# A change to a kernel

A Trainium2 kernel in Tile. Each change is traced through the code before it is run; then its result is given, and at the end why.

## The reference

~~~python
import numpy as np
import jax
import jax.numpy as jnp
def _softmax(x, axis=-1):
    return jax.nn.softmax(x, axis=axis)
def _gelu(x):
    return jax.nn.gelu(x, approximate=True)
def _silu(x):
    return jax.nn.silu(x)
def _sigmoid(x):
    return jax.nn.sigmoid(x)
def _layernorm(x, axis=-1, eps=1e-05):
    m = jnp.mean(x, axis=axis, keepdims=True)
    v = jnp.var(x, axis=axis, keepdims=True)
    return (x - m) / jnp.sqrt(v + eps)
def _scatter_add(tgt, idx, src, axis=0):
    return tgt.at[idx].add(src)
def _segment_sum(src, seg, n):
    return jax.ops.segment_sum(src, seg, n)
kernel_name = 'mk_cond_resid_d1_seqx_r2_4806c4'
def setup_inputs(seed: int=0):
    np.random.seed(seed)
    _w = jnp.asarray
    def _rec_inputs():
        import jax
        import jax.numpy as jnp
        _rk = jax.random.key(seed)
        x = 0.000341 + 1 * jax.random.normal(jax.random.fold_in(_rk, 1), (4, 1024, 512), jnp.float32)
        _lenS = 1024 - jax.random.randint(jax.random.fold_in(_rk, 7), (4,), 0, max(1, 1024 // 4) + 1, jnp.int32)
        _lenS2 = 1024 - jax.random.randint(jax.random.fold_in(_rk, 8), (4,), 0, max(1, 1024 // 4) + 1, jnp.int32)
        cond_512 = -0.003599 + 1.01223 * jax.random.normal(jax.random.fold_in(_rk, 11), (4, 256), jnp.float32)
        return (x, cond_512)
    x, cond_512 = _rec_inputs()
    def _L0_cond_setup():
        import jax, jax.numpy as jnp
        import numpy as np
        B, L, D = (8, 1024, 512)
        key = jax.random.key(seed)
        k0, k1, k2, k3 = jax.random.split(key, 4)
        hidden0 = jax.random.normal(k0, (B, D // 2), dtype=jnp.float32)
        hidden1 = jax.random.normal(k1, (B, D // 2), dtype=jnp.float32)
        x = jax.random.normal(k2, (B, L, D), dtype=jnp.float32)
        W = jax.random.normal(k3, (3 * D, D), dtype=jnp.float32) * (1.0 / np.sqrt(3 * D))
        b = jnp.zeros((D,), dtype=jnp.float32)
        return {'hidden0': hidden0, 'hidden1': hidden1, 'x': x, 'W': W, 'b': b}
    _L0_cond_all = _L0_cond_setup()
    _L0_cond_in = {k: v for k, v in _L0_cond_all.items() if k in ('W', 'b')}
    del _L0_cond_all
    return {'x': x, 'cond_512': cond_512, 'L0_cond_W': _L0_cond_in['W'], 'L0_cond_b': _L0_cond_in['b']}
def reference(x, cond_512, L0_cond_W, L0_cond_b):
    import jax
    import jax.numpy as jnp
    def _L0_cond_ref(hidden0, hidden1, x, W, b):
        import jax, jax.numpy as jnp
        import numpy as np
        B, L, D = (8, 1024, 512)
        hidden = jnp.concatenate([hidden0, hidden1], axis=-1)
        x_mean = jnp.mean(x, axis=1, keepdims=True)
        ones_L = jnp.ones((1, L, 1), dtype=x.dtype)
        fused = jnp.concatenate([x, x_mean * ones_L, hidden[:, None, :] * ones_L], axis=-1)
        relation = jax.nn.relu(jnp.einsum('bld,do->blo', fused, W) + b)
        return relation
    x = x + _L0_cond_ref(cond_512, cond_512, x, L0_cond_W, L0_cond_b)
    return x
_drawn_inputs = setup_inputs
def setup_inputs(seed=0):
    import zlib
    import numpy as np
    out = dict(_drawn_inputs(seed))
    spreads = {'L0_cond_b': (0.0, 0.1)}
    factors = {}
    for name, (base, spread) in spreads.items():
        noise = np.random.default_rng([zlib.crc32(name.encode()), seed]).standard_normal(out[name].shape)
        drawn = base * np.exp(spread * noise) if base else spread * noise
        out[name] = jnp.asarray(drawn.astype(out[name].dtype))
    for name, factor in factors.items():
        out[name] = (out[name] * factor).astype(out[name].dtype)
    return out
~~~

## The kernel

This version passes the check below.

~~~python
from contextlib import ExitStack
import random
import concourse.bass as bass
import concourse.tile as tile
from concourse import mybir
from concourse.masks import make_identity
from concourse._compat import with_exitstack
F32 = mybir.dt.float32
F32R = mybir.dt.float32r
BF16 = mybir.dt.bfloat16
AF = mybir.ActivationFunctionType
ALU = mybir.AluOpType
AX = mybir.AxisListType
PSUM = bass.MemoryType.PSUM
class Plan:
    HAND = 0.06
    PATIENCE = 0.08
    IDLE = 4.0
    ISSUE, LAND = 1.0, 0.8
    LAG, LAG_FROM, LAG_TO = 1.0, 28.0, 60.0
    LANES = 8
    CASES = ({"stretch": 1.1, "jitter": 0.15, "late": 0.8}, {"jitter": 0.1, "late": -0.6})
    FREE = {"pe": 3.0, "sp": 0.75, "act": 2.25, "dve": 1.3, "pool": 3.5}
    def __init__(self):
        self.tasks = {}
    def add(self, key, options, deps, emit, due=None, pipe=None, soft=()):
        assert key not in self.tasks, key
        self.tasks[key] = (options, list(deps), emit, due, pipe, list(soft))
    def prepare(self):
        keys = list(self.tasks)
        number = {k: n for n, k in enumerate(keys)}
        self.keys = keys
        self.options = [
            [(e.rstrip("!"), e == "pool" or e.endswith("!"), *t) for e, t in self.tasks[k][0].items()] for k in keys
        ]
        self.deps = [[number[d] for d in self.tasks[k][1]] for k in keys]
        self.soft = [[number[d] for d in self.tasks[k][5]] for k in keys]
        self.pipe = [self.tasks[k][4] for k in keys]
        self.users = [[] for _ in keys]
        later = [[] for _ in keys]
        for n in range(len(keys)):
            for d in self.deps[n]:
                self.users[d].append(n)
            for d in self.soft[n]:
                later[d].append(n)
        self.next = [u + v for u, v in zip(self.users, later)]
        self.left = [len(d) + len(v) for d, v in zip(self.deps, self.soft)]
        order, left = [], list(self.left)
        ready = [n for n, v in enumerate(left) if not v]
        while ready:
            n = ready.pop()
            order.append(n)
            for u in self.next[n]:
                left[u] -= 1
                if not left[u]:
                    ready.append(u)
        assert len(order) == len(keys), [keys[n] for n, v in enumerate(left) if v][:10]
        self.due = [0.0] * len(keys)
        for n in reversed(order):
            due, pipe = self.tasks[keys[n]][3], self.pipe[n]
            took = min(o[3] for o in self.options[n]) + (self.ISSUE + self.LAND + pipe if pipe else 0.0)
            v = [self.due[u] - took - self.HAND for u in self.users[n]] + [self.due[u] - 0.01 for u in later[n]]
            self.due[n] = min(v + ([due] if due is not None else []) or [1e3])
    def schedule(self, rank, weight=0.5, lean=None, jitter=0.0, stretch=1.0, late=0.0, order=None):
        rng = random.Random(1)
        free, pipe_free, landed = dict(self.FREE), 0.0, []
        lock, other = {"dve": 0.0, "pool": 0.0}, {"dve": "pool", "pool": "dve"}
        N = len(self.keys)
        left, end, by = list(self.left), [0.0] * N, [None] * N
        cause, last, last_pipe = [None] * N, {}, None
        ready, log = {}, []
        deps, hand = self.deps, self.HAND
        def arrival(n):
            found = []
            for o in self.options[n]:
                t, e = 0.0, o[0]
                for d in deps[n]:
                    v = end[d] if by[d] == e else end[d] + hand
                    if v > t:
                        t = v
                found.append((t, *o))
            return found
        if order is None:
            for n, v in enumerate(left):
                if not v:
                    ready[n] = arrival(n)
        for step in range(N):
            if order is None:
                could, first = [], None
                for n, found in ready.items():
                    best = None
                    for k, (t, e, locked, occ, lat) in enumerate(found):
                        s = free[e]
                        if t > s:
                            s = t
                        if locked and lock[other[e]] > s:
                            s = lock[other[e]]
                        v = s + lat + (lean[n] if k and lean else 0.0)
                        if best is None or v < best[0]:
                            best = (v, s, e, locked, occ, t, s + lat)
                    c = (best[1], rank[n], n, best)
                    could.append(c)
                    if first is None or c < first:
                        first = c
                engine = first[3][2]
                until = first[0] + max(self.PATIENCE, weight * first[3][4])
                s, _, n, (_, _, e, locked, occ, t, done) = min(
                    (c for c in could if c[3][2] == engine and c[0] <= until),
                    key=lambda c: (c[1] + self.IDLE * (c[0] - first[0]), c[0]),
                )
                del ready[n]
            else:
                e, n = order[step]
                t, e, locked, occ, lat = next(o for o in arrival(n) if o[1] == e)
                s = max(t, free[e], lock[other[e]] if locked else 0.0)
                more = 1.0 + jitter * rng.random() if e != "pe" else 1.0
                occ *= more
                done = s + lat * more
            free[e] = s + occ
            if locked:
                lock[e] = s + occ
            cause[n] = ("engine", last.get(e)) if s > t + 1e-6 else (
                "dep", max(deps[n], key=lambda d: end[d] + (hand if by[d] != e else 0.0)) if deps[n] else None)
            last[e] = n
            log.append((s, e, n))
            by[n] = e
            if self.pipe[n] is not None:
                if len(landed) >= self.LANES and landed[-self.LANES] > s:
                    s = landed[-self.LANES]
                    free[e] = s + occ
                    cause[n] = ("pipe", last_pipe)
                held = self.pipe[n] * stretch + (late if last_pipe is None else 0.0)
                if pipe_free > s + self.ISSUE and last_pipe is not None:
                    cause[n] = ("pipe", last_pipe)
                pipe_free = max(s + self.ISSUE, pipe_free) + held
                last_pipe = n
                done = pipe_free + self.LAND + (self.LAG if self.LAG_FROM < pipe_free < self.LAG_TO else 0.0)
                landed.append(done)
                by[n] = "dma"
            end[n] = done
            if order is None:
                for u in self.next[n]:
                    left[u] -= 1
                    if not left[u]:
                        ready[u] = arrival(u)
        self.end, self.cause, self.by = end, cause, by
        return max(end), log
    def search(self, rounds, seed=0, weight=0.5):
        rng = random.Random(seed)
        def state(rank, lean):
            makespan, log = self.schedule(rank, weight, lean)
            kept = self.end, self.cause, self.by
            order = [(e, n) for _, e, n in log]
            late = [self.schedule(None, order=order, **case)[0] for case in self.CASES]
            return [(makespan + sum(late)) / (1 + len(late)), rank, lean, log, *kept, makespan]
        now = found = state(list(self.due), [0.0] * len(self.due))
        for turn in range(rounds):
            heat = 0.25 * (1.0 - turn / rounds)
            rank, lean, end, cause, by = list(now[1]), list(now[2]), now[4], now[5], now[6]
            if rng.random() < 0.5:
                n = max(range(len(end)), key=lambda n: end[n])
                far, share = rng.choice((0.3, 1.0, 3.0)), rng.choice((0.1, 0.4, 0.8))
                while n is not None:
                    why, d = cause[n]
                    if why != "dep" and by[n] != "pe" and rng.random() < share:
                        rank[n] -= far * rng.random()
                        if d is not None and rng.random() < 0.3:
                            rank[d] += far * rng.random()
                    n = d
            else:
                far, share = rng.choice((0.5, 1.5, 4.0)), rng.choice((0.01, 0.05, 0.2))
                a = rng.uniform(0.0, 90.0)
                b = a + rng.choice((10.0, 30.0, 100.0))
                for n in range(len(rank)):
                    if a < end[n] < b and rng.random() < share:
                        rank[n] += far * rng.uniform(-1, 1)
                        if len(self.options[n]) > 1 and rng.random() < 0.5:
                            lean[n] = rng.choice((-1.5, -0.5, 0.0, 0.5, 1.5))
            new = state(rank, lean)
            if new[0] <= now[0] + heat * rng.random():
                now = new
                if new[0] < found[0]:
                    found = new
        return found[0], found[3], found[7]
@with_exitstack
def kernel_body(
    ctx: ExitStack,
    tc: tile.TileContext,
    x: bass.AP,
    cond: bass.AP,
    W: bass.AP,
    b: bass.AP,
    out: bass.AP,
):
    nc = tc.nc
    B, L, D = x.shape
    H = cond.shape[1]
    P = 128
    Q = 32
    NQ = P // Q
    J = D // P
    KH = H // P
    NK = L // P
    NT = B * NK
    LAST = NT - 1
    HALF = D // 2
    G = 4
    S_BUFS = 14
    O_BANKS = 5
    Z_BUFS = 3
    X_BUFS = 5
    O_BUFS = 12
    N_WARM = 5
    PARK = 8
    ALONE = NT - 2
    FOLD = (1,2,3)
    FINE = 4
    ROUNDS, SEED, WEIGHT = 2500, 1, 0.5
    const = ctx.enter_context(tc.tile_pool(name="const", bufs=1))
    xpool = ctx.enter_context(tc.tile_pool(name="xpool", bufs=X_BUFS))
    zpool = ctx.enter_context(tc.tile_pool(name="zpool", bufs=Z_BUFS))
    spool = ctx.enter_context(tc.tile_pool(name="spool", bufs=S_BUFS))
    small = ctx.enter_context(tc.tile_pool(name="small", bufs=2))
    opool = ctx.enter_context(tc.tile_pool(name="opool", bufs=O_BUFS))
    ps_o = ctx.enter_context(tc.tile_pool(name="ps_o", bufs=O_BANKS, space=PSUM))
    ps_x = ctx.enter_context(tc.tile_pool(name="ps_x", bufs=2, space=PSUM))
    ps_b = ctx.enter_context(tc.tile_pool(name="ps_b", bufs=1, space=PSUM))
    ctx.enter_context(tc.manual_schedule())
    plan = Plan()
    nc_of = {"pe": nc.tensor, "dve": nc.vector, "act": nc.scalar, "pool": nc.gpsimd, "sp": nc.sync}
    xv = x.rearrange("r (k p) d -> r p k d", p=P)
    ov = out.rearrange("r (k p) d -> r p k d", p=P)
    zv = x.rearrange("r (n t) (i d) -> r i t n d", t=Q, i=NQ)
    Wv = W.rearrange("(s p j) o -> s p j o", p=P, j=J)
    warm = const.tile([P, 512], BF16, name="warm")
    nc.vector.memset(warm, 0.0)
    one = const.tile([P, 1], F32, name="one")
    nc.vector.memset(one, 1.0)
    table_warm = const.tile([P, 1], F32, name="table_warm")
    nc.scalar.activation(table_warm, one, AF.Relu)
    ident = const.tile([P, P], F32, name="ident")
    make_identity(nc, ident)
    sums = const.tile([P, B, J, 4], F32, name="sums")
    nc.vector.memset(sums, 0.0)
    pw = ps_b.tile([P, 512], F32, tag="b", name="pw")
    def fill():
        nc.tensor.matmul(pw, lhsT=warm[:, :P], rhs=warm, start=True, stop=True)
    for _ in range(N_WARM):
        fill()
    b_sb = const.tile([P, D], F32, name="b_sb")
    nc.gpsimd.memset(b_sb, 0.0)
    ones32 = const.tile([P, P], F32, name="ones32")
    nc.gpsimd.memset(ones32, 1.0 / L)
    ones = const.tile([P, P], F32R, name="ones")
    nc.gpsimd.tensor_copy(ones, ones32)
    units = [(0, 0, 1), (0, 1, 1), (0, 2, 2), (0, 4, 4)]
    units += [(r, k, G) for r in range(1, B) for k in range(0, NK, G)]
    BY_PE = (0, 1, 2, 3)
    unit_of = {(r, k0 + i): u for u, (r, k0, n) in enumerate(units) for i in range(n)}
    first_tile = [r * NK + k0 for r, k0, n in units]
    units_of_row = [[u for u, v in enumerate(units) if v[0] == r] for r in range(B)]
    by_z = [u for u in range(len(units)) if u not in BY_PE]
    pieces = []
    for u, (r, k0, n) in enumerate(units):
        pieces += [(u, tuple(range(J)))] if n == 1 else [(u, (j,)) for j in range(J)]
    piece_of = {(u, j): c for c, (u, js) in enumerate(pieces) for j in js}
    def in_sbuf(c):
        u, js = pieces[c]
        return u not in BY_PE and js[0] % 2 == 1
    def made(t, j):
        if t < FINE:
            return [("product", t, j, n) for n in range(3)]
        return [("product", t, j)] + ([("product", t, j, "right")] if t == LAST else [])
    xs, zs, w_src = {}, {}, {}
    w_mean = const.tile([P, J, D], F32, name="w_mean")
    c_sb = const.tile([B, H], F32, name="c_sb")
    def load_x(g, i=0, n=G):
        r, k = divmod(g * G, NK)
        if not i:
            xs[g] = xpool.tile([P, G, D], F32, tag="x", name=f"x{g}")
        nc.sync.dma_start(out=xs[g][:, i : i + n], in_=xv[r, :, k + i : k + i + n, :])
    def x_tile(t):
        return xs[t // G][:, t % G, :]
    def x_here(t):
        return ("x", 0, min(t, 2)) if t < G else ("x", t // G, 0)
    def load_z(u, i):
        r, k0, n = units[u]
        if not i:
            zs[u] = zpool.tile([P, G * NQ, P], F32, tag="z", name=f"z{u}")
        i = (0, 2, 1, 3)[i]
        nc.sync.dma_start(
            out=zs[u][i * Q : (i + 1) * Q, : n * NQ],
            in_=zv[r, i, :, k0 * NQ : (k0 + n) * NQ, :],
        )
    def load_w(j):
        if not j:
            w_src["x"] = xpool.tile([P, J, D], F32, tag="x", name="w_x")
        nc.sync.dma_start(out=w_src["x"][:, j, :], in_=Wv[0, :, j])
    def load_cond():
        w_src["cond"] = xpool.tile([P, 2, KH, D], F32, tag="x", name="w_cond")
        nc.sync.dma_start(
            out=w_src["cond"], in_=W[2 * D : 3 * D].rearrange("(s h p) o -> p s h o", p=P, h=KH)
        )
    SP = {"sp": (0.42, 0.42)}
    MB = 2.66
    first_loads = [
        (("x", 0, 0), 0.8, lambda e: load_x(0, 0, 1)),
        (("w", 0), 1.5, lambda e: load_w(0)),
        (("x", 0, 1), 1.0, lambda e: load_x(0, 1, 1)),
        (("w", 1), 0.9, lambda e: load_w(1)),
        (("w", 2), 0.7, lambda e: load_w(2)),
        (("w", 3), 0.7, lambda e: load_w(3)),
        (("x", 0, 2), 1.6, lambda e: load_x(0, 2, 2)),
        (("c",), 0.05, lambda e: nc.sync.dma_start(out=c_sb, in_=cond)),
        (("b",), 0.05, lambda e: nc.sync.dma_start(out=b_sb[0:1, :], in_=b.rearrange("(o d) -> o d", o=1))),
        (("x", 1, 0), MB, lambda e: load_x(1)),
    ]
    chain = []
    for key, cost, emit in first_loads:
        plan.add(key, SP, [], emit, pipe=cost, soft=chain)
        chain = [key]
    after_first = chain
    plan.add(("w_cond",), SP, [], lambda e: load_cond(), pipe=3.1, soft=[("z", by_z[0], NQ - 1)])
    plan.add(("w_mean",), SP, [], lambda e: nc.sync.dma_start(out=w_mean, in_=Wv[1]), pipe=3.1, soft=[("w_cond",)])
    chain = after_first
    for n, u in enumerate(by_z):
        for i in range(NQ):
            deps = []
            if n >= Z_BUFS:
                deps = [("turn", c) for c in range(len(pieces)) if pieces[c][0] == by_z[n - Z_BUFS]]
            plan.add(("z", u, i), SP, deps, lambda e, u=u, i=i: load_z(u, i), pipe=MB / 2 * units[u][2] / G,
                     soft=chain)
            chain = [("z", u, i)] + ([("w_mean",)] if not n and i == NQ - 1 else [])
    x_slots = [0, "w", "cond"] + list(range(1, NT // G))
    chain = [("w_mean",)]
    for n, g in list(enumerate(x_slots))[4:]:
        deps = []
        if n >= X_BUFS:
            v = x_slots[n - X_BUFS]
            deps = ([("w_hi", j) for j in range(J)] + [("w_lo", j) for j in range(J)] if v == "w" else
                    [("add_cond", k) for k in range(KH)] if v == "cond" else
                    [("finished", v * G + i) for i in range(G)])
        plan.add(("x", g, 0), SP, deps, lambda e, g=g: load_x(g), pipe=MB, soft=chain)
        chain = [("x", g, 0)]
    w_hi = const.tile([P, J, D], F32R, name="w_hi")
    w_lo = const.tile([P, J, D], F32R, name="w_lo")
    def split_w_hi(e, j):
        if e == "act":
            nc.scalar.activation(w_hi[:, j, :], w_src["x"][:, j, :], AF.Copy)
        else:
            nc.vector.tensor_copy(w_hi[:, j, :], w_src["x"][:, j, :])
    def split_w_lo(e, j):
        nc_of[e].tensor_tensor(
            w_lo[:, j, :], w_src["x"][:, j, :], w_hi[:, j, :].bitcast(F32), ALU.subtract
        )
    for j in range(J):
        plan.add(("w_hi", j), {"act": (0.54, 0.63), "dve!": (0.37, 0.43)}, [("w", j)],
                 lambda e, j=j: split_w_hi(e, j))
        plan.add(("w_lo", j), {"dve!": (0.6, 0.69)}, [("w_hi", j)],
                 lambda e, j=j: split_w_lo(e, j))
    hi, lo, xT = {}, {}, {}
    def turn(c):
        u, js = pieces[c]
        n = units[u][2]
        if in_sbuf(c):
            v = xT[c] = spool.tile([P, G * P], F32, tag="xs", bufs=2, name=f"xT{c}")
        else:
            v = xT[c] = ps_x.tile([P, G * P], F32, tag="x", name=f"xT{c}")
        if u in BY_PE:
            for i in range(n):
                x_t = x_tile(first_tile[u] + i).rearrange("p (a j) -> p j a", j=J)
                for m, j in enumerate(js):
                    nc.tensor.transpose(v[:, (m * n + i) * P : (m * n + i + 1) * P], x_t[:, j], ident)
        else:
            nc.vector.transpose(
                v[:, : n * P].rearrange("p (n t) -> p n t", t=Q),
                zs[u].rearrange("p n (a j) -> p n j a", j=J)[:, : n * NQ, js[0], :],
            )
    def split_hi(c):
        u, js = pieces[c]
        r, m = units[u][0], units[u][2] * len(js) * P
        s = units_of_row[r].index(u)
        hi[c] = spool.tile([P, G * P], F32R, tag="hi", name=f"hi{c}")
        lo[c] = spool.tile([P, G * P], F32R, tag="lo", name=f"lo{c}")
        nc.scalar.activation(
            hi[c][:, :m], xT[c][:, :m], AF.Copy,
            accum_out=sums[:, r, js[0], s : s + 1] if units[u][2] > 1 else None,
        )
    def add_up(c):
        u, js = pieces[c]
        r = units[u][0]
        s = units_of_row[r].index(u)
        v = xT[c][:, : len(js) * P].rearrange("p (j t) -> p j t", t=P)
        nc.vector.tensor_reduce(sums[:, r, js[0] : js[-1] + 1, s], v, AX.X, ALU.add)
    def split_lo(e, c):
        u, js = pieces[c]
        m = units[u][2] * len(js) * P
        nc_of[e].tensor_tensor(
            lo[c][:, :m], xT[c][:, :m], hi[c][:, :m].bitcast(F32), ALU.subtract
        )
    kinds = {True: [], False: []}
    for c, (u, js) in enumerate(pieces):
        r, k0, n = units[u]
        whole = n == 1
        deps = ([x_here(t) for t in range(first_tile[u], first_tile[u] + n)]
                if u in BY_PE else [("z", u, i) for i in range(NQ)])
        same = kinds[in_sbuf(c)]
        if len(same) >= 2:
            deps.append(("lo", same[-2]))
            if units[pieces[same[-2]][0]][2] == 1:
                deps.append(("sum", same[-2]))
        same.append(c)
        w = n * len(js)
        plan.add(("turn", c), {"pe": (0.12 * w, 0.12 * w + 0.17)} if u in BY_PE else {"dve": (1.1, 1.13)}, deps,
                 lambda e, c=c: turn(c), soft=[("turn", c - 1)] if c else [])
        deps = [("turn", c)]
        if c >= S_BUFS:
            v, js_v = pieces[c - S_BUFS]
            deps += [d for i in range(units[v][2]) for j in js_v for d in made(first_tile[v] + i, j)]
        a = 0.07 + 0.1055 * w + (0.0 if whole else 0.2) + (0.05 if in_sbuf(c) else 0.0)
        plan.add(("hi", c), {"act": (a, a + 0.09)}, deps,
                 lambda e, c=c: split_hi(c), soft=[("hi", c - 1)] if c else [])
        a = 0.13 + 0.12 * w
        plan.add(("lo", c), {"pool": (1.25, 1.3)} if in_sbuf(c) else {"dve": (a, a + 0.06)}, [("hi", c)],
                 lambda e, c=c: split_lo(e, c), soft=[("w_lo", 0)] if c == 1 else [])
        if whole:
            plan.add(("sum", c), {"dve": (0.09 + 0.14 * w, 0.14 + 0.14 * w)}, [("turn", c)], lambda e, c=c: add_up(c),
                     soft=[("w_lo", 0)])
    wc = const.tile([P, KH, D], F32, name="wc")
    cT = const.tile([P, KH, B], F32, name="cT")
    acc, halves, his, los, totals, biases, pbs = {}, {}, {}, {}, {}, {}, {}
    def turn_cond():
        pbs["c"] = ps_b.tile([P, 512], F32, tag="b", name="pt")
        for h in range(KH):
            nc.tensor.transpose(
                pbs["c"][:, h * B : (h + 1) * B], c_sb[:, h * P : (h + 1) * P], ident[:B, :B]
            )
    def copy_cond():
        nc.vector.tensor_scalar(
            cT, pbs["c"][:, : KH * B].rearrange("p (h b) -> p h b", h=KH), float(L), None, ALU.mult
        )
    def add_cond(k):
        nc.gpsimd.tensor_tensor(wc[:, k], w_src["cond"][:, 0, k], w_src["cond"][:, 1, k], ALU.add)
    def cond_term(r, k):
        nc.vector.scalar_tensor_tensor(acc[r], wc[:, k], cT[:, k, r : r + 1], acc[r], ALU.mult, ALU.add)
    def total(r):
        totals[r] = small.tile([P, J], F32, tag="tot", name=f"tot{r}")
        nc.vector.tensor_reduce(totals[r], sums[:, r], AX.X, ALU.add)
    def acc_start(r):
        acc[r] = ps_b.tile([P, D], F32, tag="b", name=f"acc{r}")
        nc.scalar.activation(acc[r], b_sb, AF.Copy, scale=float(L))
    def mean_term(r, j):
        nc.vector.scalar_tensor_tensor(
            acc[r], w_mean[:, j, :], totals[r][:, j : j + 1], acc[r], ALU.mult, ALU.add
        )
    def acc_hi(r):
        his[r] = small.tile([P, D], F32R, tag="acc_hi", bufs=1, name=f"acc_hi{r}")
        nc.scalar.activation(his[r], acc[r], AF.Copy)
    def acc_lo(r):
        los[r] = small.tile([P, D], F32R, tag="acc_lo", bufs=1, name=f"acc_lo{r}")
        nc.vector.tensor_tensor(los[r], acc[r], his[r].bitcast(F32), ALU.subtract)
    def half(r):
        halves[r] = small.tile([P // 2, D], F32, tag="half", bufs=1, name=f"half{r}")
        nc.scalar.activation(halves[r], acc[r][P // 2 :], AF.Copy)
    def fold(r):
        nc.vector.tensor_tensor(acc[r][: P // 2], acc[r][: P // 2], halves[r], ALU.add)
    def folded_hi(r):
        his[r] = small.tile([P, D], F32R, tag="acc_hi", bufs=1, name=f"acc_hi{r}")
        nc.scalar.activation(his[r][: P // 2], acc[r][: P // 2], AF.Copy)
    def folded_lo(r):
        nc.vector.tensor_tensor(
            his[r][P // 2 :], acc[r][: P // 2], his[r][: P // 2].bitcast(F32), ALU.subtract
        )
    def bias_product(r):
        pbs[r] = ps_b.tile([P, D], F32, tag="b", name=f"pb{r}")
        parts = (his[r],) if r in FOLD else (his[r], los[r])
        for n, v in enumerate(parts):
            nc.tensor.matmul(pbs[r], lhsT=ones, rhs=v, start=not n, stop=n == len(parts) - 1)
    def bias_copy(r):
        biases[r] = small.tile([P, D], F32, tag="bias", name=f"bias{r}")
        nc.scalar.activation(biases[r], pbs[r], AF.Copy)
    plan.add(("cT_pe",), {"pe": (0.15, 0.3)}, [("c",)], lambda e: turn_cond(), soft=made(0, J - 1))
    plan.add(("cT",), {"dve": (0.07, 0.1)}, [("cT_pe",)], lambda e: copy_cond())
    for k in range(KH):
        plan.add(("add_cond", k), {"pool": (1.25, 1.3)}, [("w_cond",)], lambda e, k=k: add_cond(k))
    for r in range(B):
        deps = [("sum" if units[u][2] == 1 else "hi", c) for c, (u, js) in enumerate(pieces) if units[u][0] == r]
        plan.add(("total", r), {"dve": (0.1, 0.15)}, deps, lambda e, r=r: total(r),
                 soft=[("mean", r - 1, J - 1)] if r else [])
        plan.add(("acc_start", r), {"act": (0.54, 0.63)}, [("bias", r - 1)] if r else [("b",), ("cT",)],
                 lambda e, r=r: acc_start(r))
        done = [("acc_start", r)]
        for k in range(KH):
            plan.add(("cond_term", r, k), {"dve": (0.74, 0.8)}, done + [("add_cond", k), ("cT",)],
                     lambda e, r=r, k=k: cond_term(r, k))
            done = [("cond_term", r, k)]
        done += [("total", r), ("w_mean",)]
        for j in range(J):
            plan.add(("mean", r, j), {"dve": (0.74, 0.8)}, done, lambda e, r=r, j=j: mean_term(r, j))
            done = [("mean", r, j)]
        if r in FOLD:
            plan.add(("half", r), {"act": (0.49, 0.58)}, done, lambda e, r=r: half(r))
            plan.add(("fold", r), {"dve": (0.6, 0.66)}, [("half", r)], lambda e, r=r: fold(r))
            plan.add(("acc_hi", r), {"act": (0.54, 0.63)}, [("fold", r)], lambda e, r=r: folded_hi(r))
            plan.add(("acc_lo", r), {"dve": (0.6, 0.66)}, [("acc_hi", r)], lambda e, r=r: folded_lo(r))
        else:
            plan.add(("acc_hi", r), {"act": (0.54, 0.63)}, done, lambda e, r=r: acc_hi(r))
            plan.add(("acc_lo", r), {"dve": (0.6, 0.66)}, [("acc_hi", r)], lambda e, r=r: acc_lo(r))
        a = 0.235 if r in FOLD else 0.47
        plan.add(("pb", r), {"pe": (a, a + 0.17)}, [("acc_lo", r)], lambda e, r=r: bias_product(r))
        plan.add(("bias", r), {"act": (0.49, 0.58)}, [("pb", r)], lambda e, r=r: bias_copy(r))
    pos, outs, issued = {}, {}, {}
    passes = ((0, 0), (1, 0), (0, 1))
    def operands(t, j, n):
        r, k = divmod(t, NK)
        u = unit_of[r, k]
        p = piece_of[u, j]
        c = pieces[p][1].index(j) * units[u][2] + k - units[u][1]
        return (hi, lo)[passes[n][0]][p][:, c * P : (c + 1) * P], (w_hi, w_lo)[passes[n][1]][:, j]
    def bank(t, h=None):
        if (t, h) not in pos:
            pos[t, h] = ps_o.tile([P, D], F32, tag="po", name=f"po{t}_{h}")
        return pos[t, h]
    def columns(h):
        return slice(0, D) if h is None else slice(h * HALF, (h + 1) * HALF)
    def preload(h):
        for n, v in enumerate((his,) if B - 1 in FOLD else (his, los)):
            nc.tensor.matmul(bank(LAST, h)[:, :HALF], lhsT=ones, rhs=v[B - 1][:, columns(h)], start=not n, stop=False)
    def product(t, j, ns=(0, 1, 2), h=None):
        v = bank(t, h)
        for n in ns:
            a, m = operands(t, j, n)
            m = m[:, columns(h)]
            i = issued[t, h] = issued.get((t, h), 0) + 1
            nc.tensor.matmul(
                v[:, : m.shape[-1]], lhsT=a, rhs=m, start=(t < LAST and i == 1),
                stop=(i == 3 * J),
            )
    def o_tile(t):
        if t not in outs:
            outs[t] = opool.tile([P, D], F32, tag="o", name=f"o{t}")
        return outs[t]
    def keep(t):
        nc.scalar.activation(o_tile(t), bank(t), AF.Copy)
    def add_bias(e, t):
        o = o_tile(t)
        nc_of[e].tensor_tensor(o, o if t < PARK else bank(t), biases[t // NK], ALU.add)
    def relu(t):
        nc.scalar.activation(outs[t], outs[t], AF.Relu)
    def add_x(e, t):
        nc_of[e].tensor_tensor(outs[t], outs[t], x_tile(t), ALU.add)
    def relu_add_x(t, h=None):
        d = columns(h)
        v = outs[t] if t < LAST else bank(t, h)[:, :HALF]
        nc.vector.scalar_tensor_tensor(o_tile(t)[:, d], v, 0.0, x_tile(t)[:, d], ALU.max, ALU.add)
    def store(t, h=None):
        r, k = divmod(t, NK)
        d = columns(h)
        nc.sync.dma_start(out=ov[r, :, k, d], in_=outs[t][:, d])
    MM = 0.2345
    STEP = 3 * MM
    def due(t, j, n=0, h=0):
        return 6.5 + (t * J + j) * STEP + n * MM + h * J * STEP / 2
    for t in range(NT):
        r, k = divmod(t, NK)
        u = unit_of[r, k]
        for h in (0, 1) if t == LAST else (None,):
            first = [("freed", t - O_BANKS + (h or 0))] if t >= O_BANKS else []
            chain = made(t, J - 1)[:1] if h else made(t - 1, 0)[:1] if t else []
            if t == LAST:
                plan.add(("preload", h), {"pe": (0.118, 0.29) if B - 1 in FOLD else (0.235, 0.4)},
                         first + [("acc_lo", B - 1)],
                         lambda e, h=h: preload(h), soft=chain)
                first, chain = [], [("preload", h)]
            for j in range(J):
                c = piece_of[u, j]
                if t < FINE:
                    need = ([("hi", c), ("w_hi", j)], [("lo", c), ("w_hi", j)], [("hi", c), ("w_lo", j)])
                    for n in range(3):
                        plan.add(("product", t, j, n), {"pe": (MM, MM + 0.17)},
                                 need[n] + (first if j + n == 0 else []),
                                 lambda e, t=t, j=j, n=n: product(t, j, (n,)), due=due(t, j, n),
                                 soft=[("product", t, 0, 0)] if j + n else chain)
                    continue
                key = ("product", t, j) + (("right",) if h else ())
                cost = STEP if h is None else STEP / 2
                plan.add(key, {"pe": (cost, cost + 0.17)},
                         [("hi", c), ("lo", c), ("w_hi", j), ("w_lo", j)] + (first if not j else []),
                         lambda e, t=t, j=j, h=h: product(t, j, h=h), due=due(t, j, 0, h or 0),
                         soft=[key[:2] + (0,) + key[3:]] if j else chain)
    for t in range(NT):
        r, k = divmod(t, NK)
        room = [("stored", t - O_BUFS)] if t >= O_BUFS else []
        chain = [("freed", t - 1)] if t else []
        done = [d for j in range(J) for d in made(t, j)]
        if t == LAST:
            for h in (0, 1):
                deps = [d for d in done if (len(d) > 3) == bool(h)] + [x_here(t)] + (room if not h else [])
                plan.add(("finished", t, h), {"dve": (0.4, 0.42)}, deps, lambda e, t=t, h=h: relu_add_x(t, h),
                         due=due(t, J, 0, h), soft=[("finished", t, 0)] if h else chain)
                plan.add(("stored", t, h), SP, [("finished", t, h)], lambda e, t=t, h=h: store(t, h), pipe=MB / 8)
            continue
        if t < PARK:
            plan.add(("freed", t), {"act": (0.49, 0.58)}, done + room, lambda e, t=t: keep(t), soft=chain)
            plan.add(("biased", t), {"pool": (1.25, 1.3)}, [("freed", t), ("bias", r)],
                     lambda e, t=t: add_bias(e, t))
        elif t < ALONE:
            plan.add(("freed", t), {"dve": (0.6, 0.66)}, done + room + [("bias", r)],
                     lambda e, t=t: add_bias(e, t), soft=chain)
        else:
            plan.add(("freed", t), {"dve": (0.6, 0.66)}, done + room + [("bias", r)],
                     lambda e, t=t: add_bias(e, t), soft=chain)
            plan.add(("finished", t), {"dve!": (0.74, 0.8)}, [("freed", t), x_here(t)],
                     lambda e, t=t: relu_add_x(t), due=due(t + 1, 2))
        if t < ALONE:
            plan.add(("relu", t), {"act": (0.54, 0.63)}, [("biased" if t < PARK else "freed", t)],
                     lambda e, t=t: relu(t))
            plan.add(("finished", t), {"pool": (1.25, 1.3)} | ({"dve!": (0.62, 0.68)} if t >= NT - 6 else {}),
                     [("relu", t), x_here(t)],
                     lambda e, t=t: add_x(e, t),
                     due=due(t + (14 if t < PARK else 4), J))
        plan.add(("stored", t), SP, [("finished", t)], lambda e, t=t: store(t),
                 pipe=MB / 4, due=due(t + (17 if t < PARK else 7), J))
    plan.prepare()
    value, log, makespan = plan.search(ROUNDS, SEED, WEIGHT)
    pe_free, opened = 99.0, True
    for s, e, n in log:
        key = plan.keys[n]
        opened = opened and key[0] != "cT_pe"
        if e == "pe":
            if opened and s - pe_free > 0.35:
                for _ in range(int((s - pe_free - 0.1) / 0.43)):
                    fill()
            pe_free = s + plan.tasks[key][0][e][0]
        plan.tasks[key][2](e)
    return plan, (value, makespan), log
_INS = ["x", "cond_512", "L0_cond_W", "L0_cond_b"]
_OUTS = [((4, 1024, 512), "float32")]
def kernel(**inputs):
    import numpy as _np
    import concourse.bacc as _bacc
    import concourse.tile as _tile
    from concourse import mybir as _mybir
    from concourse.bass_utils import run_bass_kernel_spmd as _run
    nc = _bacc.Bacc("TRN2", target_bir_lowering=False, num_devices=1)
    arrays, args = {}, []
    for name in _INS:
        a = _np.ascontiguousarray(inputs[name])
        arrays[f"in_{name}_dram"] = a
        args.append(nc.dram_tensor(f"in_{name}_dram", a.shape, _mybir.dt.from_np(a.dtype), kind="ExternalInput").ap())
    for i, (shape, dtype) in enumerate(_OUTS):
        dt = _mybir.dt.from_np(_np.dtype(dtype))
        args.append(nc.dram_tensor(f"out_{i}_dram", shape, dt, kind="ExternalOutput").ap())
    with _tile.TileContext(nc) as tc:
        kernel_body(tc, *args)
    r = _run(nc, [arrays], core_ids=[0])
    return r.results[0]["out_0_dram"]
~~~

## The check

Each version is built for the chip and then run in the instruction-level simulator with its race detector on. The run must end, and the outputs must be finite and agree with the reference within bounds. A version can fail by a data race, a semaphore race, a deadlock, NaN or inf, wrong values, a read of memory that it has not written, or a refusal by the build. The simulator fills memory that was never written with NaN and refuses most reads of bytes that still belong to an earlier tile. Tile gives a tile its slot at its first write; tiles of one tag take their slots in the order in which the code first writes them, while other ready work may be reordered; a deadlock over slots is found when the kernel is built.

## Change 1, to the kernel above

~~~diff
--- before.py
+++ after.py
@@ -20,7 +20,7 @@
     LAG, LAG_FROM, LAG_TO = 1.0, 28.0, 60.0
     LANES = 8
     CASES = ({"stretch": 1.1, "jitter": 0.15, "late": 0.8}, {"jitter": 0.1, "late": -0.6})
-    FREE = {"pe": 3.0, "sp": 0.75, "act": 2.25, "dve": 1.3, "pool": 3.5}
+    FREE = {"pe": 3.0, "sp": 0.75, "act": 2.7, "dve": 1.3, "pool": 3.5}
     def __init__(self):
         self.tasks = {}
     def add(self, key, options, deps, emit, due=None, pipe=None, soft=()):
@@ -215,7 +215,7 @@
     ALONE = NT - 2
     FOLD = (1,2,3)
     FINE = 4
-    ROUNDS, SEED, WEIGHT = 2500, 1, 0.5
+    ROUNDS, SEED, WEIGHT = 2500, 0, 0.5
     const = ctx.enter_context(tc.tile_pool(name="const", bufs=1))
     xpool = ctx.enter_context(tc.tile_pool(name="xpool", bufs=X_BUFS))
     zpool = ctx.enter_context(tc.tile_pool(name="zpool", bufs=Z_BUFS))
@@ -236,6 +236,8 @@
     nc.vector.memset(warm, 0.0)
     one = const.tile([P, 1], F32, name="one")
     nc.vector.memset(one, 1.0)
+    c_sb = const.tile([B, H], F32, name="c_sb")
+    nc.scalar.dma_start(out=c_sb, in_=cond)
     table_warm = const.tile([P, 1], F32, name="table_warm")
     nc.scalar.activation(table_warm, one, AF.Relu)
     ident = const.tile([P, P], F32, name="ident")
@@ -273,7 +275,6 @@
         return [("product", t, j)] + ([("product", t, j, "right")] if t == LAST else [])
     xs, zs, w_src = {}, {}, {}
     w_mean = const.tile([P, J, D], F32, name="w_mean")
-    c_sb = const.tile([B, H], F32, name="c_sb")
     def load_x(g, i=0, n=G):
         r, k = divmod(g * G, NK)
         if not i:
@@ -305,15 +306,14 @@
     MB = 2.66
     first_loads = [
         (("x", 0, 0), 0.8, lambda e: load_x(0, 0, 1)),
-        (("w", 0), 1.5, lambda e: load_w(0)),
-        (("x", 0, 1), 1.0, lambda e: load_x(0, 1, 1)),
-        (("w", 1), 0.9, lambda e: load_w(1)),
+        (("w", 0), 2.1, lambda e: load_w(0)),
+        (("x", 0, 1), 0.7, lambda e: load_x(0, 1, 1)),
+        (("w", 1), 0.68, lambda e: load_w(1)),
         (("w", 2), 0.7, lambda e: load_w(2)),
         (("w", 3), 0.7, lambda e: load_w(3)),
-        (("x", 0, 2), 1.6, lambda e: load_x(0, 2, 2)),
-        (("c",), 0.05, lambda e: nc.sync.dma_start(out=c_sb, in_=cond)),
+        (("x", 0, 2), 1.37, lambda e: load_x(0, 2, 2)),
         (("b",), 0.05, lambda e: nc.sync.dma_start(out=b_sb[0:1, :], in_=b.rearrange("(o d) -> o d", o=1))),
-        (("x", 1, 0), MB, lambda e: load_x(1)),
+        (("x", 1, 0), 2.95, lambda e: load_x(1)),
     ]
     chain = []
     for key, cost, emit in first_loads:
@@ -411,7 +411,7 @@
                 deps.append(("sum", same[-2]))
         same.append(c)
         w = n * len(js)
-        plan.add(("turn", c), {"pe": (0.12 * w, 0.12 * w + 0.17)} if u in BY_PE else {"dve": (1.1, 1.13)}, deps,
+        plan.add(("turn", c), {"pe": (0.12 * w, 0.12 * w + 0.17) if u else (0.85, 1.0)} if u in BY_PE else {"dve": (1.1, 1.13)}, deps,
                  lambda e, c=c: turn(c), soft=[("turn", c - 1)] if c else [])
         deps = [("turn", c)]
         if c >= S_BUFS:
@@ -425,7 +425,7 @@
                  lambda e, c=c: split_lo(e, c), soft=[("w_lo", 0)] if c == 1 else [])
         if whole:
             plan.add(("sum", c), {"dve": (0.09 + 0.14 * w, 0.14 + 0.14 * w)}, [("turn", c)], lambda e, c=c: add_up(c),
-                     soft=[("w_lo", 0)])
+                     soft=[("w_lo", 1)])
     wc = const.tile([P, KH, D], F32, name="wc")
     cT = const.tile([P, KH, B], F32, name="cT")
     acc, halves, his, los, totals, biases, pbs = {}, {}, {}, {}, {}, {}, {}
@@ -479,7 +479,7 @@
     def bias_copy(r):
         biases[r] = small.tile([P, D], F32, tag="bias", name=f"bias{r}")
         nc.scalar.activation(biases[r], pbs[r], AF.Copy)
-    plan.add(("cT_pe",), {"pe": (0.15, 0.3)}, [("c",)], lambda e: turn_cond(), soft=made(0, J - 1))
+    plan.add(("cT_pe",), {"pe": (0.15, 0.3)}, [], lambda e: turn_cond(), soft=[("turn", 0)])
     plan.add(("cT",), {"dve": (0.07, 0.1)}, [("cT_pe",)], lambda e: copy_cond())
     for k in range(KH):
         plan.add(("add_cond", k), {"pool": (1.25, 1.3)}, [("w_cond",)], lambda e, k=k: add_cond(k))
@@ -580,7 +580,7 @@
                         plan.add(("product", t, j, n), {"pe": (MM, MM + 0.17)},
                                  need[n] + (first if j + n == 0 else []),
                                  lambda e, t=t, j=j, n=n: product(t, j, (n,)), due=due(t, j, n),
-                                 soft=[("product", t, 0, 0)] if j + n else chain)
+                                 soft=[("product", t, 0, 0)] if j + n else chain if t else [("cT_pe",)])
                     continue
                 key = ("product", t, j) + (("right",) if h else ())
                 cost = STEP if h is None else STEP / 2
@@ -626,7 +626,7 @@
     pe_free, opened = 99.0, True
     for s, e, n in log:
         key = plan.keys[n]
-        opened = opened and key[0] != "cT_pe"
+        opened = opened and key[0] != "product"
         if e == "pe":
             if opened and s - pe_free > 0.35:
                 for _ in range(int((s - pe_free - 0.1) / 0.43)):
~~~

### Trace

1. The hunks, in order.
   - `FREE["act"]` goes 2.25 to 2.7: planner time only.
   - `SEED` goes 1 to 0: another random walk, so another order of the same tasks.
   - `c_sb` moves up, and its load moves to `nc.scalar.dma_start`.
   - The old `c_sb` line is removed.
   - `first_loads`: new costs, and the `("c",)` entry is removed.
   - `turn` cost for unit 0 becomes (0.85, 1.0).
   - `sum` gets soft edge `("w_lo", 1)`.
   - `cT_pe` loses `("c",)` and gets soft `("turn", 0)`. It touches tag "b" of `ps_b`, bufs=1.
   - `product(0,0,0)` gets soft `("cT_pe",)`.
   - `opened` now closes at the first "product". `fill()` writes `pw`, also tag "b".

2. `c_sb` is const [4, 256] F32, written by the DMA on the scalar queue and read by `turn_cond` through `c_sb[:, h*P:(h+1)*P]`. The name is bound before both uses. `cond` is F32, with no cast and no transpose, so the Trainium skill's DMA page allows the ACT queue (HWDGE). Does the transpose wait for the data? The planner has lost the dependency, but Tile puts the semaphore on the tile's write-then-read. `ident` is likewise written earlier by `make_identity`. This closes. The DMA waits for nothing computed, so PE waiting on it forms no cycle.

3. Does any `("c",)` remain? The one user was `plan.add(("cT_pe",), ..., [("c",)], ...)`, now `[]`. The chain over `first_loads` uses whatever keys are present, and `b` follows `x 0 2`. `prepare` therefore finds every key.

4. Is there a cycle in the plan? turn 0 -> cT_pe -> product(0,0,0) -> other products. cT_pe -> cT -> acc_start 0. sum 0 waits for w_lo 1 -> w_hi 1 -> w 1, a load with only SP edges. turn 2 waits for lo 0 and sum 0 (the `same[-2]` rule), and turn 3 for lo 1 and sum 1. Nothing in w_hi or w_lo depends on a turn. The order assertion holds.

5. `ps_x` has two slots. xT0 and xT1 take both. xT2's first write follows lo 0 and sum 0, which are emitted earlier through hard edges. Those need hi 0, w_lo 1 and the w loads, which do not need the PE beyond turn 0. The slot chain stays sound. The two `sum` reads still precede the reuse of each slot.

6. `ps_b` has one slot. The writes were: N_WARM=5 fills to `pw`, then any fill before `cT_pe`, then `pt`, acc0, pb0, acc1 and so on. acc0 waits for cT (`[("b",), ("cT",)]`), pb0 waits for acc_lo 0 and the rest of the chain is unaltered. The question is `pw`: may a fill now be emitted after `pt`? If so, `pt` cannot get the slot until `pw`'s last access, which sits later on PE: a slot deadlock at build.

7. The condition follows from the loop. `opened` is updated before the test, so `product(0,0,0)` itself emits no fill. The first PE task sees `pe_free = 99.0`, so it emits none either. A late fill needs another PE task between `cT_pe` and the first product, with a gap above 0.53. The only candidate is turn 1, since turn 2 needs sum 0.

8. The loads by hand. x00: s=0.75, pipe_free 1.75+0.8=2.55, done 3.35. w0: 4.65, done 5.45. x01: 5.35, done 6.15. w1: 6.03, done 6.83.
   turn 0 starts at 3.41, PE is free at 4.26 and turn 0 ends at 4.41. `cT_pe` is then ready at 4.26. turn 1 is ready only at 6.21, outside `until`=4.34. So `cT_pe` is always second on PE, with gap 0 and no fill, and PE is free at 4.41.

9. When does product(0,0,0) start? hi 0: 4.47 to 5.052. lo 0 on DVE: 5.112, free at 5.722. w_hi 0 arrives at 5.51. On ACT it ends at 6.14; on DVE it starts at 5.722 and ends at 6.152. The product is therefore ready at 6.20 (or 6.212), and turn 1 at 6.21. The two compete inside one window (`until` = 6.20+0.117).

10. The choice is by rank plus `IDLE` times the offset. Product(0,0,0) has due 6.5. For turn 1: product(1,0,1) is due 6.5+4*0.7035+0.2345=9.55; lo 1 is 9.55-0.67-0.06=8.82; hi 1 is 8.82-0.582-0.06=8.18; turn 1 is 8.18-0.65-0.06=7.47. With 0.04 for idling it is about 7.51 against 6.5. The initial ranks put the product first, so no fill follows `pt`.

11. Can the search turn this over? `rank[n] += far * rng.uniform(-1, 1)` with `far` up to 4 can exceed 1.0, so it can. If it does, turn 1's gap is 6.21-4.41=1.8 and int(1.7/0.43)=3 fills land after `pt`: the deadlock of step 6. Such a change is reached only when `a` is below about 6.5 and the share draw picks one of these two tasks, perhaps a handful of times in 2500 rounds, and it must also be kept. By hand both orders finish product(0,0,2) near 7.39, so the cost neither favours nor forbids the flip. The random stream of seed 0 cannot be followed on paper, so this stays a possibility.

12. Other effects of a new order: tags `hi`, `lo`, `o`, `z`, `x` and `po` are reused under hard edges (`made`, `stored`, `turn`, `finished`, `freed`), so any topological order keeps their slots sound. `acc_hi` and `bias` tiles follow the chain bias r-1 -> acc_start r. Bias 1 against bias 3 (bufs=2) relies on row 1's `add_bias` reads being emitted before bias 3's first write, as before. The row 3 bias comes late, while row 1's banks must be freed for later products, so this is unlikely to bite.

13. Values: no operand, start flag or shape is altered. LAST still begins with `preload` at `start=True`. `sums` columns are unchanged. The fills write only `pw`, which no output reads.

14. Weighing: the moved condition load closes by Tile's dependency on `c_sb`. The riskiest access is a late `fill()` into `pw` after `pt`. It closes on the initial ranks of step 10, because the first product closes `opened` before turn 1 is emitted, and it would reopen only if the seed's walk swapped those two tasks. The forecast is a pass, with slot deadlock as the main alternative.

Verdict before the run: it passes the check (chance of passing: 69 in 100).

### Result

The version deadlocked.

~~~text
DeadlockException: Deadlock detected!
Tile pt_133 (needed by I-134, InstMatmult from kernel.py::435) is waiting for a slot of tag 'b' of pool 'ps_b' (bufs=1); all of that tag's slots are held by pw_99.
Tile z7_366 (needed by I-367, InstDMACopy from kernel.py::292) is waiting for a slot of tag 'z' of pool 'zpool' (bufs=3); all of that tag's slots are held by z4_139, z5_188, z6_271.
If the tiles on a line above must be live at the same time, raise bufs= for their tag or give some of them another tag.
  line 654, in kernel: with _tile.TileContext(nc) as tc:
~~~

## Trying a fix

Step 11 found it: `pt_133` (I-134) waits for the one slot of tag `b` in `ps_b`, held by `pw_99` for a later `fill()`. The `z7_366` line is likely the stalled remainder. The fills need a home that stays theirs until the first product: the bank of `po0`.

~~~diff
--- before.py
+++ after.py
@@ -245,5 +245,5 @@
     sums = const.tile([P, B, J, 4], F32, name="sums")
     nc.vector.memset(sums, 0.0)
-    pw = ps_b.tile([P, 512], F32, tag="b", name="pw")
+    pw = ps_o.tile([P, D], F32, tag="po", name="pw")
     def fill():
         nc.tensor.matmul(pw, lhsT=warm[:, :P], rhs=warm, start=True, stop=True)
@@ -510,5 +510,5 @@
         plan.add(("pb", r), {"pe": (a, a + 0.17)}, [("acc_lo", r)], lambda e, r=r: bias_product(r))
         plan.add(("bias", r), {"act": (0.49, 0.58)}, [("pb", r)], lambda e, r=r: bias_copy(r))
-    pos, outs, issued = {}, {}, {}
+    pos, outs, issued = {(0, None): pw}, {}, {}
     passes = ((0, 0), (1, 0), (0, 1))
     def operands(t, j, n):
~~~

Fills now leave `ps_b`, so `pt` is the first tile of tag `b`. `bank(0)` returns `pw`, so tag `po` needs no extra bank. Every other product follows `product(0,0,0)`, which closes `opened` and has `start=True`, so the zeros are overwritten before use. PSUM still totals 5+2+1 banks. The remaining risk is another slot order, such as `bias`, that seed 0 brings and this deadlock hid; it looks small. Chance of passing: 88 in 100.

The patched version passed the check.

The pass confirms that, once `pw` leaves `ps_b`, this build has no slot deadlock and its values stay within bounds; it does not show which PE task drew the late fill, and the patched version was not run on a chip. The patch cures the fault for the check and keeps the whole change. The second edit lets tile 0's products take over `pw`; the deadlock on tag `b` is removed by the first edit, which moves `pw` to `ps_o`. The other printed uses of tag `b` have no fill among them.

## Why change 1 failed

The slot rule comes from the check's text and the message: a one-slot tag passes to the next tile only after the last use of the one before. A `fill()` traced after `turn_cond()` is such a use, and it stands behind the transposes that need the slot.

Before the change, `opened` closed at `cT_pe`, ahead of that task's own gap test. Every fill was therefore traced before `pt`.

The patched version rests on edges, not on planned times. Every other product has a chain of soft edges back to `product(0,0,0)`. That product closes `opened` and overwrites `bank(0)` with `start=True`. No fill can follow it, whichever order the search picks.

On a chip. The build stops while the instructions are being ordered, so no program exists and nothing reaches a chip.

On a chip. The build stops while the instructions are being ordered, so no program exists and nothing reaches a chip.

The trace in hindsight. Steps 6 and 7 found the exact mechanism. Steps 11 and 14 then set it aside. Step 14 says it "closes on the initial ranks of step 10", but the emitted log is `found[3]`, the best state that the search kept over 2500 rounds, so the initial ranks close nothing.

Step 11's own arithmetic showed no cost for the swap near the first products, and `new[0] <= now[0] + heat * rng.random()` accepts ties and even losses. Such a swap should have been weighed as likely.

Step 7 names turn 1 as the only candidate "since turn 2 needs sum 0". That reason is too weak: `("sum", 0)` does not wait for the first product, so no edge keeps turn 2 behind that product either.

Step 11 also says the swap is reached "only when" one of two ranks is drawn. That is too narrow. Turn 1 opens a window to 6.21 + 0.24 = 6.45, so any delay of `("w_hi", 0)` that makes the first product ready later than that puts turn 1 first whatever the ranks. With `w_hi` 0 on DVE, step 9's own product time of 6.212 is already after turn 1's 6.21, though still inside that window, where the ranks decide.

No edge orders turn 1 behind the first product, and no line of the failing version forbids the late fill. The patched version leaves that order open and makes it harmless.

To carry over. When a change widens the span in which filler matmuls may be emitted, check that no other tile of their one-slot tag is first written inside that span in any order the planner's edges allow. Initial ranks do not close such a question when a random search picks the emitted order.
